# A change to a kernel

A Trainium2 kernel in raw Bass. Each change is traced through the code before it is run; then its result is given, and at the end why.

## The inputs

From the reference program:

~~~python
kernel_name = 'mk_adaln_d1_jaxref_r8_da27e5'
~~~

The reference program's inputs, by name, type and shape:

~~~text
L0_attn_x: float32 [32, 256, 128]
L0_attn_in_proj_w: float32 [256, 128]
L0_attn_in_proj_b: float32 [256]
L0_attn_conv_w: float32 [128, 1, 4]
L0_attn_conv_b: float32 [128]
L0_attn_A_log: float32 [128, 32]
L0_attn_B_w: float32 [32, 128]
L0_attn_B_b: float32 [32]
L0_attn_C_w: float32 [32, 128]
L0_attn_C_b: float32 [32]
L0_attn_dt_w: float32 [128, 128]
L0_attn_dt_b: float32 [128]
L0_attn_out_w: float32 [128, 128]
L0_attn_out_b: float32 [128]
L0_attn_ln_g: float32 [128]
L0_attn_ln_beta: float32 [128]
L0_ffn_Wg: float32 [128, 8]
L0_ffn_Wu: float32 [8, 128, 256]
L0_ffn_Wd: float32 [8, 256, 128]
L0_ffn_W1: float32 [128, 256]
L0_ffn_W2: float32 [256, 128]
L0_c: float32 [32, 128]
L0_wmod: float32 [128, 768]
~~~

## The kernel

This version passes the check below. Parts that the changes do not touch are left out, as marked.

~~~python
from contextlib import ExitStack
import numpy as np
import concourse.bass as bass
from concourse import mybir
F32 = mybir.dt.float32
BF16 = mybir.dt.bfloat16
U32 = mybir.dt.uint32
ALU = mybir.AluOpType
ACT = mybir.ActivationFunctionType
NB, L, D, N, K = 32, 256, 128, 32, 4
F, E, MOD = 256, 8, 6
P = 128
T = 16
TOK = T * NB
NT = TOK // P
SPT = P // NB
CH = L // T
BQ = P // N
BG = NB // BQ
HT = T // 2
COLS = P // NB
FT = F // P
EX = E + 1
ROWS = 32
HALVES = 2
HG = BG // HALVES
HBUF = 2
BATCHES, PER = 4, 4
TILES = (2 * TOK - E) // P + E
SIZES = [min(PER, TILES - m * PER) for m in range(BATCHES)]
SLOTS = TILES * P
SHARED = BATCHES
TAKES = 2
FAR = 1.0e9
CLIP, EPS = 10.0, 1e-5
DT_MIN, DT_MAX, DT_IN_MAX = 0.001, 0.2, 20.0
GATE_MIN = 0.25
UPS = [(2, SHARED), (8, 0), (9, 1), (12, 2), (13, 3)]
DECAYS_AT = [(0, 1, 0, 0, 4), (1, 1, 0, 4, 12), (2, 1, 0, 12, 14), (4, 1, 0, 14, 19), (5, 1, 0, 19, 23), (6, 1, 0, 23, N),
             (7, 0, 1, 0, 6), (8, 0, 1, 6, 10), (10, 0, 1, 10, 15), (11, 0, 1, 15, 22), (12, 0, 1, 22, 26), (14, 0, 1, 26, N)]
EXP_TABLE_AT = (4, 10, 14)
WORK = [
# ... lines 43 to 59 left out
STAGES = ("norm", "prep", "scan", "post", "ffn", "moe")
LAG = {"norm": -2, "prep": -1, "scan": 0, "post": 1, "ffn": 2, "moe": 3}
USES = {s: sum(u[2] == s for u in WORK) for s in STAGES}
ROUNDS = range(-2, CH)
TAIL = ("down3", "turn_y", "proj", "turn2", "logits")
DENSE = (CH - 2, CH - 1)
ORDER = [(q, e) for q in DENSE for e in range(EX)]
def active(stage, c):
    return 0 <= c - LAG[stage] < CH
def work_before(c):
    return sum(USES[s] * min(max(c - LAG[s], 0), CH) for s in STAGES)
def work_count(name, c):
    if c == CH:
        return work_before(CH) + 1 + TAIL.index(name)
    n = 0
    for _, _, stage, use in WORK:
        n += active(stage, c)
        if use == name:
            return work_before(c) + n
    raise KeyError(name)
def up_place(m, c):
    return len(UPS) * (c - LAG["ffn"]) + [batch for _, batch in UPS].index(m)
def up_of(n):
    return UPS[n % len(UPS)][1], n // len(UPS) + LAG["ffn"]
def down_round(m, c):
    return c + (m == 3)
def weights_loaded(m, q):
    return 16 * (sum(SIZES[m % 2::2]) * q + sum(SIZES[m % 2:m + 1:2]))
def macros(body):
    for c in ROUNDS:
        body(c)
def adaln_block(nc, x, in_w, in_b, conv_w, conv_b, a_log, b_w, b_b, c_w, c_b, dt_w, dt_b, out_w, out_b,
                ln_g, ln_beta, wg, w_ffn, c_t, wmod, out, slots_in, slots_out):
    ctx = ExitStack()
    with ctx:
        def sb(name, shape, dt=F32):
            return ctx.enter_context(nc.sbuf_tensor(name, shape, dt))
        def ps(name, shape):
            return ctx.enter_context(nc.psum_tensor(name, shape, F32))
        def sem(name):
            return ctx.enter_context(nc.semaphore(name))
# ... lines 101 to 124 left out
        scale_b = sb("scale_b", [P, 1, D])
        gate_b = sb("gate_b", [P, 1, D])
        b_b_row = sb("b_b_row", [P, N])
        row_mask = sb("row_mask", [P, ROWS])
# ... lines 129 to 190 left out
        shares = sb("shares", [P, 2, TAKES, NT])
        xg = sb("xg", [P, 2, PER, D])
        xg_t = sb("xg_t", [P, PER * P])
        yo = sb("yo", [P, 2, PER, D])
        yg = sb("yg", [P, TAKES, NT, D])
        base = sb("base", [P, 2, NT, D])
        hid = sb("hid", [P, HBUF, FT, TOK])
        w_dense = decay[:, 0:E * (F + FT * D) // (N * BQ), :, :].rearrange("p g n b -> p (g n b)")\
            .rearrange("p (e f) -> p e f", e=E)
        pick = counts[:, 0:TAKES * NT, :].rearrange("p (i j) e -> p i j e", i=TAKES)
        cw = starts[:, 0:NT, :]
        wmod_sb = hid[:, 0, :, :].rearrange("p f t -> p (f t)")[:, 0:MOD * D]
        gate_t = hid[:, 1, 0, :].rearrange("p (i d) -> p i d", i=4)
        scan_ps = ps("scan_ps", [P, BG // 2, 4 * D])
        y_ps = ps("y_ps", [P, NT, D])
        up_ps = [ps(f"up_ps{f}", [P, TOK]) for f in range(FT)]
# ... lines 207 to 278 left out
        dense_gelu = [sem(f"dense_gelu{f}") for f in range(FT)]
        dense_full = sem("dense_full")
        dense_read = sem("dense_read")
        pick_step = sem("pick_step")
        last_step = sem("last_step")
        base_step = sem("base_step")
        final_step = sem("final_step")
        stored = sem("stored")
        block = ctx.enter_context(nc.Block())
        params = [(in_w_sb[:, :], in_w), (in_b_sb[:, :], in_b), (conv_w_sb[:, :], conv_w), (conv_b_sb[:, :], conv_b),
# ... lines 289 to 291 left out
                  (cond[:, :], c_t), (wmod_sb[:, :], wmod)]
        x_steps = x.rearrange("b (c j t) d -> c t b j d", c=CH, t=SPT)
        out_steps = out.rearrange("b (c j t) d -> c t b j d", c=CH, t=SPT)
        LOADS = 16 * (SPT + 1)
        MOVES = 16 * SPT
        GATHERS = 16 * TAKES * NT
        def rows(t):
            return slice(t * NB, (t + 1) * NB)
        def dense_bank(n, f):
            return up_ps[f][:, :] if n % 2 == 0 else scan_ps[:, 2 + f, :]
        def at_step(k):
            return [u[1:] for u in WORK if u[0] == k]
        @block.sync
        def _(sp):
            def load_x(q):
                for t in range(SPT):
                    sp.dma_start(x_in[rows(t), 0:NT, :], x_steps[q, t]).then_inc(x_loaded, 16)
                ahead = min(q + 1, CH - 1) if isinstance(q, int) else q + 1
                sp.dma_start(x_in[rows(0), NT, :], x_steps[ahead, 0][:, 0, :]).then_inc(x_loaded, 16)
            for i, (dst, src) in enumerate(params):
                if i % 2 == 0:
# ... lines 313 to 317 left out
            for dst in slots_in:
                for m in range(0, TILES, 2 * PER):
                    n = min(2 * PER, TILES - m)
                    sp.dma_start(dst[m * P:(m + n) * P, :].rearrange("(u p) d -> p u d", p=P),
                                 xg[:, :, :, :].rearrange("p s u d -> p (s u) d")[:, 0:n, :]).then_inc(zeroed, 16)
            def find_experts(q, m):
                return [sp.value_load(expert[0:1, q % 2, s:s + 1], min_val=0, max_val=E - 1)
                        for s in range(m * PER, m * PER + SIZES[m])]
            def load_weights(m, q, experts):
                if m < 2 and q >= 1:
                    sp.wait_ge(work_full, work_count(f"down{m + 2}", q + 1 + m))
                if m >= 2:
                    sp.wait_ge(work_full, work_count(f"down{m - 2}", q + 2))
                for u in range(SIZES[m]):
                    sp.dma_start(w_batch[:, m % 2, u, :],
                                 w_ffn[bass.ds(experts[m * PER + u] + 1, 1)].rearrange("o p f -> (o p) f"))\
                      .then_inc(w_loaded[m % 2], 16)
            def load_slots(m, q):
                if m < 2 and q >= 1:
                    sp.wait_ge(work_full, work_count(f"turnx{m + 2}", q + 1))
                if m >= 2:
                    sp.wait_ge(work_full, work_count(f"turnx{m - 2}", q + 2))
                sp.dma_start(xg[:, m % 2, 0:SIZES[m], :],
                             slots_in[q % 2][m * PER * P:(m * PER + SIZES[m]) * P, :].rearrange("(u p) d -> p u d", p=P))\
                  .then_inc(xg_loaded[m % 2], 16)
            def store_slots(m, q):
                sp.wait_ge(work_read, work_count(f"down{m}", down_round(m, q + 2)))
                if m < 2 and q >= 2:
                    sp.wait_ge(gathered, GATHERS * (q - 1))
                sp.dma_start(slots_out[q % 2][m * PER * P:(m * PER + SIZES[m]) * P, :].rearrange("(u p) d -> p u d", p=P),
                             yo[:, m % 2, 0:SIZES[m], :]).then_inc(yo_stored[m % 2], 16)
            def store_out(q):
                for t in range(SPT):
                    sp.dma_start(out_steps[q, t], base[rows(t), q % 2, :, :]).then_inc(stored, 16)
            def body(c):
                norm, prep, scan, post, ffn, moe = (active(s, c) for s in STAGES)
                if moe:
                    store_slots(2, c - 3)
                    store_slots(3, c - 3)
                if ffn:
                    q = c - 2
                    sp.wait_ge(expert_done, q + 1)
                    experts = find_experts(q, 0)
                    load_weights(0, q, experts)
                    experts += find_experts(q, 1)
                    sp.wait_ge(scattered, GATHERS * (q + 1))
                    load_slots(0, q)
                    load_slots(1, q)
                    load_weights(1, q, experts)
                    experts += find_experts(q, 2) + find_experts(q, 3)
                    load_slots(2, q)
                    load_slots(3, q)
                    load_weights(2, q, experts)
                    load_weights(3, q, experts)
                if scan:
                    if c >= 1:
                        sp.wait_ge(x2_step, 3 * c)
                    for t in range(SPT):
                        sp.dma_start(x_res[rows(t), :, :], x_steps[c, t]).then_inc(x_res_loaded, 16)
                if ffn:
                    store_slots(0, c - 2)
                    store_slots(1, c - 2)
                if c == CH - 1:
                    sp.wait_ge(decay_turned, HALVES * (T * c + SPT))
                    for e in range(E):
                        sp.dma_start(w_dense[:, e, :], w_ffn[e + 1]).then_inc(dense_in, 16)
                if 0 < c + 3 < CH:
                    sp.wait_ge(xn_done, (NT + 1) * (c + 3))
                    load_x(c + 3)
                if moe:
                    q = c - 3
                    sp.wait_ge(final_step, 2 * (q + 1))
                    store_out(q)
            macros(body)
            q = CH - 3
            store_slots(2, q)
            store_slots(3, q)
            sp.wait_ge(final_step, 2 * (q + 1))
            store_out(q)
            sp.wait_ge(stored, MOVES * (q + 1))
            sp.wait_ge(final_step, 2 * (q + 2))
            store_out(q + 1)
            sp.wait_ge(last_step, 2)
            store_out(q + 2)
            sp.wait_ge(stored, MOVES * CH)
        CONSTS = 3 + 1 + 3
        CLIPPED = 3 + 1 + 5 + E + 2 + E * PER + TILES + 1
        SCALED = CLIPPED + 3
        @block.gpsimd
        def _(pool):
            nc.gpsimd.memset(ident[:, :], 0.0).then_inc(ident_set, 1)
            nc.gpsimd.memset(row_mask[:, :], 0.0).then_inc(ident_set, 1)
            pool.wait_ge(ident_set, 2)
            nc.gpsimd.affine_select(out=ident[:, :], in_=ident[:, :], compare_op=ALU.not_equal, fill=1.0, base=0,
                                    pattern=[[-1, P]], channel_multiplier=1).then_inc(diag_set, 1)
            for i in range(P // ROWS):
                pool.wait_ge(diag_set, i + 1)
                nc.gpsimd.affine_select(out=row_mask[:, :], in_=row_mask[:, :], compare_op=ALU.not_equal, fill=1.0,
                                        base=-i * ROWS, pattern=[[-1, ROWS]], channel_multiplier=1).then_inc(diag_set, 1)
            pool.wait_ge(diag_set, P // ROWS + 1)
            nc.gpsimd.memset(ones[:, :], 1.0).then_inc(ident_set, 1)
            pool.wait_ge(ident_set, 3)
            nc.gpsimd.affine_select(out=tri[:, :], in_=ones[:, :], compare_op=ALU.is_gt, fill=0.0, base=0,
                                    pattern=[[1, P]], channel_multiplier=-1).then_inc(diag_set, 1)
            pool.wait_ge(set_up, CONSTS)
            def settle():
                pool.wait_ge(started, 1)
            def inverse_root(var, ve, rstd, n, mv_done, ve_done, rstd_done, q, per):
                pool.wait_ge(mv_done, per * (q + 1))
                nc.gpsimd.tensor_tensor(ve[:, :], var, eps_t[:, 0:1].broadcast_to([P, n]), ALU.add).then_inc(ve_done, 1)
                pool.wait_ge(ve_done, q + 1)
                nc.gpsimd.tensor_tensor(rstd[:, :], ve[:, :], minus_half[:, 0:1].broadcast_to([P, n]),
                                        ALU.pow).then_inc(rstd_done, 1)
            def b_tile(half, i, q):
                if i == 0:
                    pool.wait_ge(b_kept, q + 1)
                    if q >= 1:
                        pool.wait_ge(added, HALVES * (T * (q - 1) + HT * (half + 1)))
                j = 2 * half + i
                last = nc.gpsimd.tensor_tensor(
                    b_rows[:, j, :, :, :],
                    b_tok[:, j, :].unsqueeze(1).unsqueeze(3).broadcast_to([P, ROWS // BQ, N, BQ]),
                    row_mask[:, :].rearrange("p (a b) -> p a b", b=BQ).unsqueeze(2).broadcast_to([P, ROWS // BQ, N, BQ]),
                    ALU.mult)
                if i == 1:
                    last.then_inc(rows_done[half], 1)
            def make_dtx(q):
                pool.wait_ge(dt_done, q + 1)
                if q >= 1:
                    pool.wait_ge(work_full, work_count("dtx1", q - 1))
                nc.gpsimd.tensor_tensor(dtx[:, :], dt[:, q % 2, :], xs[:, :], ALU.mult).then_inc(dtx_done, 1)
            def gather(q, i, tiles=range(NT)):
                for j in tiles:
                    nc.gpsimd.indirect_dma_start(
                        yg[:, i, j, :], None, slots_out[q % 2][:, :],
                        bass.IndirectOffsetOnAxis(ap=place[:, q % 2, i * NT + j:i * NT + j + 1], axis=0))\
                      .then_inc(gathered, 16)
            def body(c):
                norm, prep, scan, post, ffn, moe = (active(s, c) for s in STAGES)
                later = not isinstance(c, int)
                for k in range(T):
                    if k == 0 and scan:
                        b_tile(1, 0, c)
                        b_tile(1, 1, c)
                    if k == 1 and prep and c >= 0:
                        q = c + 1
                        pool.wait_ge(work_read, work_count("xc", c))
                        if later or q >= 1:
                            pool.wait_ge(xs_done, q)
                        n = (K + K) * q
                        for tap in range(K):
                            dst = cv if tap == 0 else scratch
                            if tap == 1 and q >= 1:
                                pool.wait_ge(dt_done, q)
# ... lines 472 to 524 left out
                    if k == 9 and ffn:
                        q = c - 2
                        pool.wait_ge(x2_step, 3 * (q + 1))
                        pool.wait_ge(base_step, 2 * q + 1)
                        nc.gpsimd.tensor_tensor(base[:, q % 2, :, :], base[:, q % 2, :, :], x2[:, :, :],
                                                ALU.add).then_inc(base_step, 1)
                    if k == 10:
# ... lines 532 to 575 left out
                    if k == 15 and moe:
                        q = c - 3
                        pool.wait_ge(weighed, q + 1)
                        pool.wait_ge(base_step, 2 * (q + 1))
                        nc.gpsimd.tensor_tensor(yg[:, 0, :, :], yg[:, 0, :, :], gate_b[:, :, :].broadcast_to([P, NT, D]),
                                                ALU.mult).then_inc(final_step, 1)
                        pool.wait_ge(final_step, 2 * q + 1)
                        nc.gpsimd.tensor_tensor(base[:, q % 2, :, :], base[:, q % 2, :, :], yg[:, 0, :, :],
                                                ALU.add).then_inc(final_step, 1)
            macros(body)
# ... lines 586 to 591 left out
            pool.wait_ge(base_step, 2 * (q - 1) + 1)
            nc.gpsimd.tensor_tensor(base[:, (q - 1) % 2, :, :], base[:, (q - 1) % 2, :, :], x2[:, :, :],
                                    ALU.add).then_inc(base_step, 1)
            inverse_root(mv2[:, :, 1], ve2, rstd2, NT, mv2_done, ve2_done, rstd2_done, q, NT)
# ... lines 596 to 615 left out
            pool.wait_ge(base_step, 2 * (q - 1))
            nc.gpsimd.tensor_tensor(yg[:, 0, :, :], yg[:, 0, :, :], gate_b[:, :, :].broadcast_to([P, NT, D]),
                                    ALU.mult).then_inc(final_step, 1)
            pool.wait_ge(final_step, 2 * (q - 2) + 1)
            nc.gpsimd.tensor_tensor(base[:, (q - 2) % 2, :, :], base[:, (q - 2) % 2, :, :], yg[:, 0, :, :],
                                    ALU.add).then_inc(final_step, 1)
            pool.wait_ge(dense_read, EX)
            nc.gpsimd.tensor_tensor(xg[:, 0, :, :], xg[:, 0, :, :], gate_b[:, :, :].broadcast_to([P, NT, D]),
                                    ALU.mult).then_inc(final_step, 1)
            pool.wait_ge(final_step, 2 * (q - 1) + 1)
            nc.gpsimd.tensor_tensor(base[:, (q - 1) % 2, :, :], base[:, (q - 1) % 2, :, :], xg[:, 0, :, :],
                                    ALU.add).then_inc(final_step, 1)
            pool.wait_ge(x2_step, 3 * (q + 1))
            pool.wait_ge(base_step, 2 * q + 1)
            nc.gpsimd.tensor_tensor(base[:, q % 2, :, :], base[:, q % 2, :, :], x2[:, :, :],
                                    ALU.add).then_inc(base_step, 1)
        @block.scalar
        def _(act):
# ... lines 634 to 641 left out
            def settle():
                act.wait_ge(started, 1)
            def exp_table():
                act.preload_act_table_set("natural_log_exp_and_others")
            def full(name, c):
                act.wait_ge(work_full, work_count(name, c))
            def decays(half, q, n0, n1):
                if n0 == 0:
                    act.wait_ge(dt_done, q + 1)
                    if not isinstance(q, int) or q >= 1:
                        act.wait_ge(decay_turned, HALVES * (T * (q - 1) + HT * (half + 1)))
                for n in range(n0, n1):
                    tokens = slice(half * HT * NB, (half + 1) * HT * NB)
                    groups = slice(half * HT * BG, (half + 1) * HT * BG)
                    nc.scalar.activation(decay[:, groups, n, :], dt[:, q % 2, tokens].rearrange("p (g b) -> p g b", b=BQ), ACT.Exp,
                                         scale=neg_a[:, n:n + 1]).then_inc(decay_made[half], 1)
            def gelu(m, c):
                n = up_place(m, c)
                width = TOK if m == SHARED else SIZES[m] * P
                for f in range(FT):
                    act.wait_ge(up_done[f], n + 1)
                    if f == 0 and n >= HBUF:
                        old, at = up_of(n - HBUF)
                        act.wait_ge(work_full, work_count(f"down{old}", down_round(old, at)))
                    nc.scalar.activation(hid[:, n % HBUF, f, 0:width], up_ps[f][:, 0:width], ACT.Gelu).then_inc(gelu_done[f], 1)
            def keep_slots(m, c):
                full(f"turnx{m}", c)
                n = up_place(m, c)
                if n >= 1:
                    act.wait_ge(up_done[FT - 1], n)
                nc.scalar.activation(xg_t[:, 0:SIZES[m] * P], work[:, 0:SIZES[m] * P], ACT.Copy).then_inc(work_read, 1)
            def keep_down(m, c):
                full(f"down{m}", c)
                n = 2 * (c - (3 if m == 3 else 2)) + m // 2
                if n >= 1:
                    act.wait_ge(yo_stored[m % 2], 16 * n)
                nc.scalar.activation(yo[:, m % 2, 0:SIZES[m], :].rearrange("p u d -> p (u d)"), work[:, 0:SIZES[m] * D],
                                     ACT.Copy).then_inc(work_read, 1)
            def dtx_half(half, q):
                if not isinstance(q, int) or q >= 1:
                    act.wait_ge(added, HALVES * (T * (q - 1) + HT * (half + 1)))
                nc.scalar.activation(dtx_tok[:, 2 * half:2 * half + 2, :],
                                     work[:, 0:2 * D].rearrange("p (j d) -> p j d", d=D), ACT.Copy).then_inc(work_read, 1)
            def body(c):
                norm, prep, scan, post, ffn, moe = (active(s, c) for s in STAGES)
                for k in range(T):
# ... lines 688 to 706 left out
                    if k == 3 and prep:
# ... lines 708 to 712 left out
                        for i in range(P // ROWS):
                            last = nc.scalar.activation(
                                xs[:, :].rearrange("p (j i s b) -> p i j s b", j=NT, i=P // ROWS, s=SPT)[:, i],
                                cv[:, :].rearrange("p (j s i b) -> p i j s b", j=NT, i=P // ROWS, s=SPT)[:, i],
                                ACT.Silu, bias=conv_b_sb[:, 0:1])
                        last.then_inc(xs_done, 1)
# ... lines 719 to 725 left out
                                             bias=in_b_sb[:, 1:2]).then_inc(work_read, 1)
                    if k == 5 and prep:
                        q = c + 1
                        act.wait_ge(work_read, work_count("dt", c))
                        nc.scalar.activation(dt_raw[:, :], dt_raw[:, :], ACT.Exp).then_inc(dt_exp_done, 1)
                        act.wait_ge(dt_exp_done, q + 1)
                        nc.scalar.activation(dt_raw[:, :], dt_raw[:, :], ACT.Ln, bias=1.0).then_inc(dt_log_done, 1)
                    if k == 5 and scan:
                        full("dtx1", c)
                        dtx_half(1, c)
                    if k == 7 and ffn:
                        q = c - 2
                        act.wait_ge(gap_done, q + 1)
                        nc.scalar.activation(rt[:, 1, :], rt[:, 0, :], ACT.Exp).then_inc(gap_exp, 1)
                    if k == 8 and ffn:
                        keep_slots(0, c)
                    if k == 9 and ffn:
                        gelu(0, c)
                        keep_slots(1, c)
                    if k == 10 and ffn:
                        gelu(1, c)
                    if k == 11 and ffn:
                        keep_down(0, c)
                        keep_slots(2, c)
                    if k == 12 and ffn:
                        keep_down(1, c)
                    if k == 13 and ffn:
                        keep_slots(3, c)
                        gelu(2, c)
                    if k == 13 and prep:
                        full("dtx0", c)
                        dtx_half(0, c + 1)
                    if k == 14 and ffn:
                        gelu(3, c)
                    if k == 14 and post:
                        full("turn2", c)
                        nc.scalar.activation(h2_t[:, :], work[:, :], ACT.Copy).then_inc(work_read, 1)
                    if k == 15 and norm:
                        full("turn", c)
                        nc.scalar.activation(h_t[:, 0:TOK], work[:, :], ACT.Copy).then_inc(work_read, 1)
                    if k in EXP_TABLE_AT and (c >= 0 or prep and k == EXP_TABLE_AT[0]):
                        exp_table()
                    for at, half, lag, n0, n1 in DECAYS_AT:
                        if at == k and (prep if lag else scan):
                            decays(half, c + lag, n0, n1)
            macros(body)
            def dense_gelus(n):
                if n == 0:
                    act.wait_ge(work_full, work_count("down2", CH - 1))
                elif n == 1:
                    act.wait_ge(work_full, work_count("down3", CH))
                else:
                    act.wait_ge(dense_full, n - 1)
                for f in range(FT):
                    act.wait_ge(dense_up[f], n + 1)
                    nc.scalar.activation(hid[:, n % HBUF, f, :], dense_bank(n, f), ACT.Gelu).then_inc(dense_gelu[f], 1)
            def gap(q):
                act.wait_ge(gap_done, q + 1)
                nc.scalar.activation(rt[:, 1, :], rt[:, 0, :], ACT.Exp).then_inc(gap_exp, 1)
            act.wait_ge(y_done, T * CH)
            act.wait_ge(work_full, work_count("turn_y", CH - 1))
            nc.scalar.activation(y_tok[:, :, :], y_ps[:, :, :], ACT.Copy).then_inc(y_kept, 1)
            keep_down(3, CH)
            gap(CH - 2)
            for n, (q, e) in enumerate(ORDER):
                if (q, e) == (CH - 1, 0):
                    full("turn2", CH)
                    act.wait_ge(dense_up[FT - 1], n)
                    nc.scalar.activation(h2_t[:, :], work[:, :], ACT.Copy).then_inc(work_read, 1)
                dense_gelus(n)
                if (q, e) == (CH - 1, 1):
                    exp_table()
                    gap(CH - 1)
        @block.vector
        def _(dve):
            nc.vector.memset(x_in[:, NT, :], 0.0).then_inc(set_up, 1)
            nc.vector.memset(c_diag[:, :, :], 0.0).then_inc(diag_clear, 1)
            nc.vector.memset(xg[:, :, :, :], 0.0).then_inc(cleared, 1)
            nc.vector.memset(edge[:, 0, :], 1.0).then_inc(set_up, 1)
            dve.wait_ge(diag_set, P // ROWS + 1)
            nc.vector.tensor_reduce(group_mask[:, :], row_mask[:, :].rearrange("p (a b) -> p b a", b=BQ),
                                    mybir.AxisListType.X, ALU.add).then_inc(set_up, 1)
            dve.wait_ge(set_up, 3)
            nc.vector.memset(edge[:, 0, CH - 1:CH], 0.0).then_inc(set_up, 1)
            nc.vector.memset(eps_t[:, :], EPS).then_inc(set_up, 1)
            nc.vector.memset(minus_half[:, :], -0.5).then_inc(set_up, 1)
            nc.vector.memset(zero_t[:, :], 0.0).then_inc(set_up, 1)
            nc.vector.memset(xc[:, 0:2 * NB], 0.0).then_inc(set_up, 1)
            nc.vector.memset(state[:, 1, :], 0.0).then_inc(set_up, 1)
            for e in range(E):
                nc.vector.memset(iota_e[:, 0, e:e + 1], float(e)).then_inc(set_up, 1)
            nc.vector.memset(hot[:, TAKES * NT, :], 0.0).then_inc(set_up, 1)
            nc.vector.memset(limits[:, :, :, :], FAR).then_inc(set_up, 1)
            n = 3 + 1 + 5 + E + 2
            dve.wait_ge(set_up, n)
            for e in range(1, E + 1):
                for i in range(PER):
                    nc.vector.memset(limits[:, e, 0:e, i:i + 1], float(i * P)).then_inc(set_up, 1)
            for i in range(TILES):
                nc.vector.memset(iota_s[:, i, :], float(i)).then_inc(set_up, 1)
            n += E * PER + TILES + 1
            def moments(src, bn, mv, tiles, mv_done):
                for j in range(tiles):
                    nc.vector.bn_stats(bn[:, j, :], src[:, j, :])
                nc.vector.drain()
                for j in range(tiles):
                    nc.vector.bn_aggr(mv[:, j, :], bn[:, j, :]).then_inc(mv_done, 1)
            def normalise(dst, src, mv, rstd, tiles, done):
                for j in range(tiles):
                    nc.vector.tensor_scalar(dst[:, j, :], src[:, j, :], mv[:, j, 0:1], rstd[:, j:j + 1],
                                            ALU.subtract, ALU.mult).then_inc(done, 1)
            dve.wait_ge(x_loaded, LOADS)
            moments(x_in, bn1, mv1, NT + 1, mv1_done)
            dve.wait_ge(params_in, 16 * len(params))
            nc.vector.tensor_scalar(neg_a[:, :], neg_a[:, :], -5.0, 2.0, ALU.max, ALU.min).then_inc(set_up, 1)
            dve.wait_ge(a_exp, 1)
            nc.vector.tensor_scalar(neg_a[:, :], neg_a[:, :], -1.0, None, ALU.mult).then_inc(set_up, 1)
            n += 1
            dve.wait_ge(rstd1_done, 1)
            normalise(h, x_in, mv1, rstd1, NT + 1, xn_done)
            dve.wait_ge(mod_ready, 1)
            sa, ca, ga, sb_ = (up_ps[0][:, i * D:(i + 1) * D] for i in range(4))
            cb, gb = (up_ps[1][:, i * D:(i + 1) * D] for i in range(2))
            nc.vector.tensor_copy(shift_a[:, 0, :], sa).then_inc(set_up, 1)
            nc.vector.tensor_scalar(scale_a[:, 0, :], ca, 1.0, None, ALU.add).then_inc(set_up, 1)
            nc.vector.tensor_copy(shift_b[:, 0, :], sb_).then_inc(set_up, 1)
            nc.vector.tensor_scalar(scale_b[:, 0, :], cb, 1.0, None, ALU.add).then_inc(set_up, 1)
            n += 4
            for g, dst in ((ga, gate_t[:, 3, :]), (gb, gate_b[:, 0, :])):
                dve.wait_ge(set_up, n)
                nc.vector.tensor_scalar(gate_t[:, 0, :], g, -1.0, None, ALU.mult).then_inc(set_up, 1)
                nc.vector.tensor_scalar(gate_t[:, 1, :], g, 0.0, 2.0, ALU.is_ge, ALU.mult).then_inc(set_up, 1)
                dve.wait_ge(set_up, n + 2)
                nc.vector.tensor_tensor(gate_t[:, 0, :], g, gate_t[:, 0, :], ALU.max).then_inc(set_up, 1)
                nc.vector.tensor_scalar(gate_t[:, 1, :], gate_t[:, 1, :], -1.0, None, ALU.add).then_inc(set_up, 1)
                dve.wait_ge(set_up, n + 4)
                nc.vector.scalar_tensor_tensor(out=dst, in0=gate_t[:, 0, :], scalar=GATE_MIN, in1=gate_t[:, 1, :],
                                               op0=ALU.max, op1=ALU.mult).then_inc(set_up, 1)
                n += 5
            dve.wait_ge(set_up, n)
            nc.vector.tensor_tensor(gate_g[:, 0, :], gate_t[:, 3, :], g_row[:, :], ALU.mult).then_inc(set_up, 1)
            dve.wait_ge(set_up, n + 1)
            nc.vector.tensor_tensor(gate_beta[:, 0, :], gate_t[:, 3, :], beta_row[:, :], ALU.mult).then_inc(started, 1)
            def settle():
                dve.wait_ge(started, 1)
            def full(name, c):
                dve.wait_ge(work_full, work_count(name, c))
            def first_convolution():
                dve.wait_ge(work_read, work_count("xc", -1))
                nc.vector.tensor_scalar(cv[:, :], xc[:, 0:TOK], conv_w_sb[:, 0:1], None, ALU.mult).then_inc(conv_step, 1)
                for tap in range(1, K):
                    dve.wait_ge(conv_step, 2 * tap - 1)
                    if tap == K - 1:
                        dve.wait_ge(work_read, work_count("xc_next", -1))
                    nc.vector.scalar_tensor_tensor(out=cv[:, :], in0=xc[:, tap * NB:tap * NB + TOK],
                                                   scalar=conv_w_sb[:, tap:tap + 1], in1=cv[:, :],
                                                   op0=ALU.mult, op1=ALU.add).then_inc(conv_step, 2)
                dve.wait_ge(conv_step, 2 * K - 1)
                nc.vector.tensor_scalar(xc[:, 0:2 * NB], xc[:, TOK:TOK + 2 * NB], 0.0, None, ALU.add).then_inc(conv_step, 1)
            def c_diagonal(half):
                nc.vector.scalar_tensor_tensor(
                    out=c_diag[:, half * HT * BG:(half + 1) * HT * BG, 0:BQ],
                    in0=work[:, 0:HT * NB].rearrange("p (g b) -> p g b", b=BQ), scalar=c_b_col[:, 0:1],
                    in1=group_mask[:, :].unsqueeze(1).broadcast_to([P, HT * BG, BQ]),
                    op0=ALU.add, op1=ALU.mult).then_inc(work_read, 1)
            def half_of(i):
                return scan_ps[:, i * HG // 2:(i + 1) * HG // 2, 0:2 * D]
            def rows_of_state(k, i):
                return state[:, k % 2, i * HG * D:(i + 1) * HG * D].rearrange("p (a d) -> p a d", d=2 * D)
            def decay_state(k, c):
                n = T * c + k
                for i in range(HALVES):
                    dve.wait_ge(decay_turned, HALVES * n + i + 1)
                    if not isinstance(c, int) or n >= 1:
                        dve.wait_ge(state_done, HALVES * (n - 1) + i + 1)
                    nc.vector.tensor_tensor(half_of(i), half_of(i), rows_of_state(k + 1, i), ALU.mult).then_inc(decayed, 1)
            def clip_state(k, c):
                n = T * c + k
                for i in range(HALVES):
                    dve.wait_ge(added, HALVES * n + i + 1)
                    if i == 0 and (not isinstance(c, int) or n >= 2):
                        dve.wait_ge(y_done, n - 1)
                    nc.vector.tensor_scalar(rows_of_state(k, i), half_of(i), -CLIP, CLIP, ALU.max,
                                            ALU.min).then_inc(state_done, 1)
            def body(c):
                norm, prep, scan, post, ffn, moe = (active(s, c) for s in STAGES)
                for k in range(T):
# ... lines 913 to 958 left out
                    if k == 8 and ffn:
                        q = c - 2
                        full(f"down{SHARED}", c)
                        if q >= 2:
                            dve.wait_ge(stored, MOVES * (q - 1))
                        nc.vector.tensor_tensor(base[:, q % 2, :, :], work[:, :].rearrange("p (j d) -> p j d", d=D),
                                                gate_b[:, :, :].broadcast_to([P, NT, D]), ALU.mult).then_inc(base_step, 1)
                        dve.wait_ge(base_step, 2 * q + 1)
                        nc.vector.sem_inc(work_read, 1)
# ... lines 968 to 1042 left out
            ROUTE = 4
            def keep_down(m, c):
                full(f"down{m}", c)
                n = 2 * (c - 2) + m // 2
                if n >= 1:
                    dve.wait_ge(yo_stored[m % 2], 16 * n)
                nc.vector.tensor_copy(yo[:, m % 2, :, :].rearrange("p u d -> p (u d)"), work[:, :]).then_inc(work_read, 1)
            def find_top(q):
                nc.vector.drain()
                for j in range(NT):
                    nc.vector.max(top_v[:, j, :], lg[:, j, :])
                nc.vector.drain()
                nc.vector.tensor_tensor(rt[:, 0, :], top_v[:, :, 1], top_v[:, :, 0], ALU.subtract).then_inc(gap_done, 1)
            def find_index(q):
                for j in range(NT):
                    nc.vector.max_index(top_i[:, j, :], top_v[:, j, :], lg[:, j, :]).then_inc(index_done, 1)
            def mark_taken(q):
                dve.wait_ge(index_done, NT * (q + 1))
                nc.vector.tensor_copy(top_f[:, :, :], top_i[:, :, 0:2]).then_inc(route_step, 1)
                dve.wait_ge(route_step, ROUTE * q + 1)
                if q >= 1:
                    dve.wait_ge(rank_made, q)
                for i in range(TAKES):
                    nc.vector.tensor_tensor(hot[:, i * NT:(i + 1) * NT, :], iota_e[:, :, :].broadcast_to([P, NT, E]),
                                            top_f[:, :, i:i + 1].broadcast_to([P, NT, E]), ALU.is_equal).then_inc(hot_done, 1)
            def share(q):
                dve.wait_ge(gap_exp, q + 1)
                n = ROUTE * q
                nc.vector.tensor_scalar(rt[:, 2, :], rt[:, 1, :], 1.0, None, ALU.add).then_inc(route_step, 1)
                dve.wait_ge(route_step, n + 2)
                nc.vector.reciprocal(shares[:, q % 2, 0, :], rt[:, 2, :]).then_inc(route_step, 1)
                dve.wait_ge(route_step, n + 3)
                nc.vector.tensor_tensor(shares[:, q % 2, 1, :], rt[:, 1, :], shares[:, q % 2, 0, :],
                                        ALU.mult).then_inc(route_step, 1)
            G = TAKES * NT
            RANK = 5
            def take_counts(q):
                dve.wait_ge(rank_made, q + 1)
                nc.vector.tensor_copy(counts[:, :, :], up_ps[1][:, 0:(G + 1) * E].rearrange("p (g e) -> p g e", e=E))\
                  .then_inc(rank_read, 1)
# ... lines 1083 to 1105 left out
            def find_experts(q):
                n = 2 * q
                nc.vector.tensor_tensor(beyond[:, :, :], ends[:, 1:E + 1].unsqueeze(1).broadcast_to([P, TILES, E]),
                                        iota_s[:, :, :].broadcast_to([P, TILES, E]), ALU.is_le).then_inc(expert_step, 1)
                dve.wait_ge(expert_step, n + 1)
                nc.vector.tensor_reduce(expert_f[:, :], beyond[:, :, :], mybir.AxisListType.X, ALU.add).then_inc(expert_step, 1)
                dve.wait_ge(expert_step, n + 2)
                if q >= 2:
                    dve.wait_ge(w_loaded[1], weights_loaded(BATCHES - 1, q - 2))
                nc.vector.tensor_scalar(expert[:, q % 2, :], expert_f[:, :], float(E - 1), None, ALU.min).then_inc(expert_done, 1)
            def weigh_first(q):
                dve.wait_ge(gathered, GATHERS * (q + 1))
                nc.vector.tensor_tensor(yg[:, 0, :, :], yg[:, 0, :, :],
                                        shares[:, q % 2, 0, :].unsqueeze(2).broadcast_to([P, NT, D]), ALU.mult)\
                  .then_inc(half_weighed, 1)
            def weigh_second(q):
                dve.wait_ge(half_weighed, q + 1)
                for j in range(NT):
                    last = nc.vector.scalar_tensor_tensor(
                        out=yg[:, 0, j, :], in0=yg[:, 1, j, :], scalar=shares[:, q % 2, 1, j:j + 1], in1=yg[:, 0, j, :],
                        op0=ALU.mult, op1=ALU.add)
                last.then_inc(weighed, 1)
            macros(body)
            def top(q):
                full("logits", q + 1)
                nc.vector.tensor_copy(lg[:, :, :], work[:, 0:NT * E].rearrange("p (j e) -> p j e", e=E)).then_inc(work_read, 1)
                find_top(q)
                find_index(q)
            def weights_of(q):
                dve.wait_ge(index_done, NT * (q + 1))
                nc.vector.tensor_copy(top_f[:, :, :], top_i[:, :, 0:2]).then_inc(route_step, 1)
                share(q)
                n = (TAKES + TAKES + 1) * (q - DENSE[0])
                for i in range(TAKES):
                    nc.vector.tensor_tensor(pick[:, i, :, :], iota_e[:, :, :].broadcast_to([P, NT, E]),
                                            top_f[:, :, i:i + 1].broadcast_to([P, NT, E]), ALU.is_equal).then_inc(pick_step, 1)
                dve.wait_ge(pick_step, n + TAKES)
                dve.wait_ge(route_step, ROUTE * (q + 1))
                for i in range(TAKES):
                    nc.vector.tensor_tensor(pick[:, i, :, :], pick[:, i, :, :],
                                            shares[:, q % 2, i, :].unsqueeze(2).broadcast_to([P, NT, E]),
                                            ALU.mult).then_inc(pick_step, 1)
                dve.wait_ge(pick_step, n + 2 * TAKES)
                nc.vector.tensor_tensor(cw[:, :, :], pick[:, 0, :, :], pick[:, 1, :, :], ALU.add).then_inc(pick_step, 1)
            def read_dense(n):
                q, e = ORDER[n]
                bank = scan_ps[:, n % 2, :].rearrange("p (j d) -> p j d", d=D)
                acc = xg[:, q % 2, :, :]
                dve.wait_ge(dense_full, n + 1)
                if e == 0:
                    dve.wait_ge(stored, MOVES * (q - 1))
                    nc.vector.tensor_tensor(base[:, q % 2, :, :], bank, gate_b[:, :, :].broadcast_to([P, NT, D]),
                                            ALU.mult).then_inc(base_step, 1)
                    dve.wait_ge(base_step, 2 * q + 1)
                    nc.vector.sem_inc(dense_read, 1)
                elif e == 1:
                    dve.wait_ge(pick_step, (TAKES + TAKES + 1) * (q - DENSE[0] + 1))
                    nc.vector.tensor_tensor(acc, bank, cw[:, :, 0:1].broadcast_to([P, NT, D]), ALU.mult)\
                      .then_inc(dense_read, 1)
                else:
                    dve.wait_ge(dense_read, n)
                    for j in range(NT):
                        last = nc.vector.scalar_tensor_tensor(out=acc[:, j, :], in0=bank[:, j, :],
                                                              scalar=cw[:, j, e - 1:e], in1=acc[:, j, :],
                                                              op0=ALU.mult, op1=ALU.add)
                    last.then_inc(dense_read, 1)
            q = CH - 1
            top(q - 1)
            full("turn_y", CH)
            for j in range(NT):
                tokens = slice(j * P, (j + 1) * P)
                last = nc.vector.tensor_tensor(
                    yz[:, tokens].rearrange("p (s g b) -> p s g b", g=COLS, b=BQ),
                    work[:, tokens].rearrange("p (g s b) -> p s g b", g=COLS, b=BQ),
                    z_act[:, q % 2, tokens].rearrange("p (s g b) -> p s g b", g=COLS, b=BQ), ALU.mult)
            last.then_inc(work_read, 1)
            weights_of(q - 1)
            read_dense(0)
            full("proj", CH)
            dve.wait_ge(h_res_done, q + 1)
            dve.wait_ge(x2_step, 3 * q)
            nc.vector.tensor_tensor(o[:, :, :].rearrange("p j d -> p (j d)"), work[:, :],
                                    h_res[:, q % 2, :], ALU.add).then_inc(work_read, 1)
            dve.wait_ge(work_read, work_count("proj", CH))
            moments(o, bn2, mv2, NT, mv2_done)
            dve.wait_ge(rstd2_done, q + 1)
            normalise(o, o, mv2, rstd2, NT, on_done)
            read_dense(1)
            read_dense(2)
            dve.wait_ge(x2_step, 3 * (q + 1))
            moments(x2, bn3, mv3, NT, mv3_done)
            read_dense(3)
            dve.wait_ge(rstd3_done, q + 1)
            dve.wait_ge(work_full, work_count("turn2", CH - 1))
            dve.wait_ge(scattered, GATHERS * (q - 1))
            normalise(h2, x2, mv3, rstd3, NT, n2_done)
            for e in (4, 5, 6):
                read_dense(e)
            weigh_first(q - 2)
            read_dense(7)
            weigh_second(q - 2)
            read_dense(8)
            top(q)
            weights_of(q)
            for e in range(EX):
                read_dense(EX + e)
            dve.wait_ge(dense_read, 2 * EX)
            nc.vector.tensor_tensor(xg[:, q % 2, :, :], xg[:, q % 2, :, :], gate_b[:, :, :].broadcast_to([P, NT, D]),
                                    ALU.mult).then_inc(last_step, 1)
            dve.wait_ge(last_step, 1)
            dve.wait_ge(base_step, 2 * (q + 1))
            nc.vector.tensor_tensor(base[:, q % 2, :, :], base[:, q % 2, :, :], xg[:, q % 2, :, :],
                                    ALU.add).then_inc(last_step, 1)
        @block.tensor
        def _(pe):
            pe.wait_ge(cond_ready, 1)
            nc.tensor.matmul(up_ps[0][:, :], cond[:, :], wmod_sb[:, 0:4 * D], start=True, stop=True)
            nc.tensor.matmul(up_ps[1][:, 0:2 * D], cond[:, :], wmod_sb[:, 4 * D:], start=True, stop=True).then_inc(mod_ready, 1)
            pe.wait_ge(started, 1)
            pe.wait_ge(diag_set, 1)
            def free_work(name, c):
                count = work_count(name, c) - 1
                if not isinstance(c, int) or count >= 1:
                    pe.wait_ge(work_read, count)
            def place_of(k, g):
                return k // SPT * P + g // 2 * ROWS + k % SPT * BG + g % 2 * BQ
            def turn_decays(k, q):
                n = T * q + k
                if k % HT == 0:
                    pe.wait_ge(decay_made[k // HT], N * (q + 1))
                for i in range(HALVES):
                    if not isinstance(q, int) or n >= 1:
                        pe.wait_ge(state_done, HALVES * (n - 1) + i + 1)
                    for g in range(i * HG, (i + 1) * HG):
                        at = place_of(k, g)
                        last = nc.tensor.matmul(scan_ps[:, g // 2, g % 2 * D:(g % 2 + 1) * D],
                                                decay[:, at // BQ, :, :].rearrange("p n b -> p (n b)"), ident[:, :],
                                                start=(g % 2 == 0), stop=True, is_transpose=True, skip_group_check=True)
                    last.then_inc(decay_turned, 1)
            def add_inputs(k, q):
                n = T * q + k
                if k == 0:
                    pe.wait_ge(work_read, work_count("dtx0", q - 1))
                    pe.wait_ge(rows_done[0], q + 1)
                if k == HT:
                    pe.wait_ge(work_read, work_count("dtx1", q))
                    pe.wait_ge(rows_done[1], q + 1)
                j = k // SPT
                for i in range(HALVES):
                    pe.wait_ge(decayed, HALVES * n + i + 1)
                    for g in [*range(i * HG, (i + 1) * HG, 2), *range(i * HG + 1, (i + 1) * HG, 2)]:
                        strip = slice(g // 2 * ROWS, (g // 2 + 1) * ROWS)
                        at = k % SPT * BG + g % 2 * BQ
                        last = nc.tensor.matmul(scan_ps[:, g // 2, g % 2 * D:(g % 2 + 1) * D],
                                                b_rows[strip, j, at // BQ, :, :].rearrange("p n b -> p (n b)"),
                                                dtx_tok[strip, j, :], start=False, stop=True, skip_group_check=True)
                    last.then_inc(added, 1)
            def read_out(k, q):
                n = T * q + k
                pe.wait_ge(state_done, HALVES * (n + 1))
                if k == 0:
                    pe.wait_ge(work_read, work_count("c0", q - 1))
                    if not isinstance(q, int) or q >= 1:
                        pe.wait_ge(y_kept, q)
                if k == HT:
                    pe.wait_ge(work_read, work_count("c1", q))
                blocks = c_diag[:, :, :].rearrange("p g b -> p (g b)")
                for g in range(BG):
                    tile, place = g % COLS, k % SPT * (BG // COLS) + g // COLS
                    at = place_of(k, g) // BQ * NB - place * BQ
                    last = nc.tensor.matmul(y_ps[rows(tile), k // SPT, :], blocks[:, at:at + NB],
                                            state[:, k % 2, g * D:(g + 1) * D], start=(place == 0),
                                            stop=(place == NB // BQ - 1))
                last.then_inc(y_done, 1)
            def turn(src, tiles):
                for i, j in enumerate(tiles):
                    last = nc.tensor.transpose(work[:, i * P:(i + 1) * P], src(j), ident[:, :])
                return last
            def use(name, c):
                free_work(name, c)
                if name in ("dtx0", "dtx1"):
                    q = c + 1 if name == "dtx0" else c
                    pe.wait_ge(dtx_done, q + 1)
# ... lines 1289 to 1316 left out
                elif name[:5] == "turnx":
                    m = int(name[5])
                    q = c - 2
                    pe.wait_ge(xg_loaded[m % 2], 16 * (2 * q + m // 2 + 1))
                    last = turn(lambda j: xg[:, m % 2, j, :], range(SIZES[m]))
                elif name == "proj":
                    for j in range(NT):
# ... lines 1324 to 1343 left out
            def uses(k, place, c):
                for where, stage, name in at_step(k):
                    if where == place and active(stage, c):
                        use(name, c)
# ... lines 1348 to 1403 left out
            def dense_products(n):
                q, e = ORDER[n]
                if n == 0:
                    for f in range(FT):
# ... lines 1408 to 1419 left out
            def dense_down(n):
                q, e = ORDER[n]
                w = w_shared if e == 0 else w_dense[:, e - 1, :]
                if n < 2:
                    pe.wait_ge(state_done, HALVES * T * CH)
                else:
                    pe.wait_ge(dense_read, n - 1)
                for f in range(FT):
                    pe.wait_ge(dense_gelu[f], n + 1)
                for j in range(NT):
                    for f in range(FT):
                        last = nc.tensor.matmul(scan_ps[:, n % 2, j * D:(j + 1) * D], hid[:, n % HBUF, f, j * P:(j + 1) * P],
                                                w[:, F + f * D:F + (f + 1) * D], start=(f == 0), stop=(f == FT - 1))
                last.then_inc(dense_full, 1)
            read_out(T - 1, CH - 1)
            use("down3", CH)
# ... lines 1436 to 1439 left out
            use("proj", CH)
            for n in range(2, EX):
                dense_products(n)
                dense_down(n - 1)
            use("turn2", CH)
            dense_down(EX - 1)
            dense_products(EX)
            dense_products(EX + 1)
            use("logits", CH)
            dense_down(EX)
            for n in range(EX + 2, 2 * EX):
                dense_products(n)
                dense_down(n - 1)
            dense_down(2 * EX - 1)
_INS = ["x", "in_w", "in_b", "conv_w", "conv_b", "a_log", "b_w", "b_b", "c_w", "c_b", "dt_w", "dt_b", "out_w",
        "out_b", "ln_g", "ln_beta", "wg", "w_ffn", "c_t", "wmod"]
def kernel(**inputs):
# ... lines 1457 to 1459 left out
    def rows_of(v):
        return np.broadcast_to(v, (P, v.shape[0]))
    laid = {
# ... lines 1463 to 1479 left out
        "w_ffn": np.concatenate([
            np.concatenate([g["ffn_W1"][None], g["ffn_Wu"]]),
            np.concatenate([g["ffn_W2"][None], g["ffn_Wd"]]).reshape(EX, FT, P, D).transpose(0, 2, 1, 3).reshape(EX, P, FT * D),
        ], axis=2),
        "c_t": np.tile(g["c"].T, (1, SPT)),
# ... lines 1485 to 1488 left out
    for name in _INS:
        a = np.ascontiguousarray(laid[name])
        arrays[f"in_{name}"] = a
        args.append(nc.dram_tensor(f"in_{name}", a.shape, mybir.dt.from_np(a.dtype), kind="ExternalInput").ap())
    args.append(nc.dram_tensor("out_y", (NB, L, D), F32, kind="ExternalOutput").ap())
    for name in ("slots_in", "slots_out"):
        args.append([nc.dram_tensor(f"{name}{i}", (SLOTS, D), F32, kind="Internal").ap() for i in range(2)])
# ... lines 1496 to 1499 left out
~~~

## The check

Each version is built for the chip and then run in the instruction-level simulator with its race detector on. The run must end, and the outputs must be finite and agree with the reference within bounds. A version can fail by a data race, a semaphore race, a deadlock, NaN or inf, wrong values, a read of memory that it has not written, or a refusal by the build. The simulator fills memory that was never written with NaN and refuses most reads of bytes that still belong to an earlier tile. The race detector takes semaphore waits and drains, with what follows from them, as order. Queue order serves between TensorE's matmuls and transposes, except in the row-tile case below; on another engine it does not order a compute instruction's write after an earlier compute instruction's read, whatever the distance. It also counts as data races, when nothing orders them, two engines on one PSUM bank and 32-partition quadrant, reads included; two matmuls from different row tiles of one tiling mode into one bank and quadrant; and two Pool instructions in which different Q7 cores both read or both write the same 16 partitions, the cores being counted from each operand's start partition. A wait on an engine's compute instruction covers its earlier compute instructions. Most reads of SBUF or PSUM bytes last written under another tensor's name are refused, padding included.

## Change 1, to the kernel above

~~~diff
--- before.py
+++ after.py
@@ -397,8 +397,9 @@
             sp.wait_ge(stored, MOVES * (q + 1))
             sp.wait_ge(final_step, 2 * (q + 2))
             store_out(q + 1)
-            sp.wait_ge(last_step, 2)
-            store_out(q + 2)
+            sp.wait_ge(last_step, 6)
+            for t in range(0, SPT, 2):
+                sp.dma_start(out_steps[q + 2, t], base[rows(t), (q + 2) % 2, :, :]).then_inc(stored, 16)
             sp.wait_ge(stored, MOVES * CH)
         CONSTS = 3 + 1 + 3
         CLIPPED = 3 + 1 + 5 + E + 2 + E * PER + TILES + 1
@@ -793,6 +794,9 @@
                     act.wait_ge(dense_up[FT - 1], n)
                     nc.scalar.activation(h2_t[:, :], work[:, :], ACT.Copy).then_inc(work_read, 1)
                 dense_gelus(n)
+            act.wait_ge(last_step, 6)
+            for t in range(1, SPT, 2):
+                act.dma_start(out_steps[CH - 1, t], base[rows(t), (CH - 1) % 2, :, :]).then_inc(stored, 16)
                 if (q, e) == (CH - 1, 1):
                     exp_table()
                     gap(CH - 1)
@@ -1207,15 +1211,25 @@
             read_dense(8)
             top(q)
             weights_of(q)
-            for e in range(EX):
+            for e in range(EX - 2):
                 read_dense(EX + e)
-            dve.wait_ge(dense_read, 2 * EX)
-            nc.vector.tensor_tensor(xg[:, q % 2, :, :], xg[:, q % 2, :, :], gate_b[:, :, :].broadcast_to([P, NT, D]),
-                                    ALU.mult).then_inc(last_step, 1)
-            dve.wait_ge(last_step, 1)
+            acc, total = xg[:, q % 2, :, :], base[:, q % 2, :, :]
+            dve.wait_ge(dense_read, 2 * EX - 2)
+            nc.vector.tensor_tensor(acc, acc, gate_b[:, :, :].broadcast_to([P, NT, D]), ALU.mult).then_inc(last_step, 1)
             dve.wait_ge(base_step, 2 * (q + 1))
-            nc.vector.tensor_tensor(base[:, q % 2, :, :], base[:, q % 2, :, :], xg[:, q % 2, :, :],
-                                    ALU.add).then_inc(last_step, 1)
+            for n in (2 * EX - 2, 2 * EX - 1):
+                e = ORDER[n][1]
+                bank = scan_ps[:, n % 2, :].rearrange("p (j d) -> p j d", d=D)
+                dve.wait_ge(last_step, 1 + 2 * (n - 2 * EX + 2))
+                nc.vector.tensor_tensor(total, total, acc, ALU.add).then_inc(last_step, 1)
+                dve.wait_ge(dense_full, n + 1)
+                dve.wait_ge(last_step, 2 + 2 * (n - 2 * EX + 2))
+                for j in range(NT):
+                    last = nc.vector.scalar_tensor_tensor(out=acc[:, j, :], in0=bank[:, j, :], scalar=cw[:, j, e - 1:e],
+                                                          in1=gate_b[:, 0, :], op0=ALU.mult, op1=ALU.mult)
+                last.then_inc(last_step, 1)
+            dve.wait_ge(last_step, 5)
+            nc.vector.tensor_tensor(total, total, acc, ALU.add).then_inc(last_step, 1)
         @block.tensor
         def _(pe):
             pe.wait_ge(cond_ready, 1)
~~~

### Trace

1. The diff, hunk by hunk.
 - Sync tail: the wait on `last_step` goes from 2 to 6, and `store_out(q + 2)` becomes DMAs for even t only. It touches `base` slot (q+2)%2, `out_steps` and `stored`.
 - Scalar tail: `act.wait_ge(last_step, 6)` and a loop of DMAs for odd t are inserted directly after `dense_gelus(n)`, at a shallower indentation. The lines `if (q, e) == (CH - 1, 1):`, `exp_table()` and `gap(CH - 1)` keep their old indentation below them. It touches `stored`, `gap_exp` and the activation table.
 - Vector tail: the last two `read_dense` calls are replaced by a two-trip loop over `scan_ps` banks 0 and 1, `acc`, `total`, `cw` and `gate_b`, with `last_step` rising to 6.

2. Constants. CH = L // T = 256 // 16 = 16. EX = 9. SPT = P // NB = 4. MOVES = 64. DENSE = (14, 15), so ORDER has 18 entries, (14,0)..(14,8) and (15,0)..(15,8). The case (15, 1) is n = 10.

3. Sync hunk. At that point q = CH - 3 = 13, so q + 2 = 15 and the slot is 15 % 2 = 1. The sync queue stores t = 0, 2 and the scalar queue t = 1, 3. Together these are 4 DMAs and 64 increments, so chunk 15 still adds MOVES and `sp.wait_ge(stored, MOVES * CH)` asks for 1024, the full total of all chunks. Each DMA writes its own rows of the output. Could an earlier `stored` wait be met by the scalar queue's increments? The scalar ones come after `last_step` 6, and the last Vector wait on `stored`, `MOVES * (q - 1)` = 896 in `read_dense` with n = 9, comes before any `last_step` increment. That pairing adds no new ambiguity.

4. Operand legality for the scalar DMA. A DMA issued from ACT is a hardware-descriptor DMA by the Trainium skill's DMA page, SBUF to HBM with no cast, so it is legal there. `rows(t)` is defined before the engine blocks.

5. Vector hunk, numbers. The loop `for e in range(EX - 2)` runs n = 9..15. `dense_read` then stands at 9 + 7 = 16, and the new wait `dense_read, 2 * EX - 2` asks for 16. The first product with `gate_b` brings `last_step` to 1.
 - Trip n = 16: the wait is 1, the add gives 2; after `dense_full` 17 and wait 2, `acc` is rewritten from bank 0, giving 3.
 - Trip n = 17: the wait is 3, the add gives 4; after `dense_full` 18 and wait 4, `acc` is rewritten from bank 1, giving 5.
 - The final wait is 5 and the add gives 6.
 The counts match the two waits on 6.

6. Does the tensor engine still get its release? `dense_down(n)` waits `dense_read, n - 1`: for n = 16 that is 15 and for n = 17 it is 16. Both are reached by the shortened loop. Bank 0 was last read at n = 14 (increment 15) and bank 1 at n = 15 (increment 16), so each overwrite follows its read.

7. Operands and values of the new instruction. `bank[:, j, :]` is the only PSUM input, `gate_b[:, 0, :]` is in SBUF, and `cw[:, j, e - 1:e]` is a per-partition scalar; e is 7 and 8. The result is bank · cw · gate, which is what gating the full sum would have added. `total` gets gated experts 1..6, then 7, then 8. `base` is complete after `base_step` 32, which is waited for before the first add. Within a trip the rewrite of `acc` waits for the add that reads it. Pool's tail uses slot (q-1)%2 = 0 of `base` and `xg[:, 0]`, while this code uses slot 1. The arithmetic and ordering of this hunk hold.

8. Scalar hunk, control flow. The inserted `act.wait_ge(last_step, 6)` is at the level of `for n, (q, e) in enumerate(ORDER):`, so that loop now ends at `dense_gelus(n)`. The next loop is `for t in range(1, SPT, 2):`, and its body holds the DMA and then the old `if (q, e) == (CH - 1, 1):`. Is this syntactically valid? Yes: the `if` has the depth of the DMA line, and q and e keep their values from the finished loop. Those values are (15, 8).

9. When does the `if` fire? For t = 1 and t = 3 it compares (15, 8) with (15, 1), which is false both times. So `exp_table()` and `gap(CH - 1)` are never emitted. Even a true test would have put them behind the wait for `last_step` 6.

10. Who needs `gap(15)`? It holds `nc.scalar.activation(rt[:, 1, :], rt[:, 0, :], ACT.Exp).then_inc(gap_exp, 1)`. The increments to `gap_exp` are: in `body`, at k == 7 with ffn active, c = 2..15 gives q = 0..13, which is 14 increments; then `gap(CH - 2)` makes 15. No other printed line increments it. The scalar regions left out of the print (688 to 706, 708 to 712, 719 to 725) are unseen, but the passing count of one per chunk, with wait `gap_exp, q + 1`, is fully met by the printed calls.

11. The consumer: Vector calls `top(q)` and `weights_of(q)` with q = 15. `weights_of` calls `share(15)`, whose first line is `dve.wait_ge(gap_exp, q + 1)`, that is 16. The semaphore stays at 15. Vector stops here, before `read_dense(9)`, with `dense_read` at 9.

12. The other engines then. `dense_down(9)` and `dense_down(10)` need `dense_read` 8 and 9, which are present; `dense_down(11)` needs 10 and never starts. Scalar runs into `dense_gelus(13)`, which needs `dense_full` 12, while only 0..10 completed (11), so it stalls there at the latest. Sync waits on `last_step` 6, still 0. Lines of `dense_products` are left out, but they are unlikely to raise `gap_exp` from the tensor queue.

13. Does some other fault come first? The new stores and the new Vector loop lie behind the blocked wait, so none of their accesses happens. Up to that wait the only difference in executed work is the missing table preload and Exp; the Gelu products before it are unchanged. The build sees legal instructions.

14. Weighing. The rewritten Vector tail and the split store are consistent by steps 3 to 7. The misplaced insertion detaches `gap(CH - 1)` from the ORDER loop, and `gap_exp` ends one short of 16 on every schedule. The forecast is a hang: Vector waits in `share(15)`, and tensor, scalar and sync queue up behind it.

Verdict before the run: it deadlocks (chance of passing: 2 in 100).

### Result

The version deadlocked.

~~~text
DeadlockException: Deadlock detected!
simulate(): machine quiescent with 11 timeline(s) still parked — deadlock:
  Core 0: DVE is stuck at I-13548 (TensorScalarPtr, kernel.py:1075): gap_exp (Sem153) is 15 and must be >= 16. Everything found on this core that adds to it has run; ACT I-8242 (Activation, kernel.py:785) is the last in program order.
  Core 0: SP is stuck at I-4016 (DMACopy, kernel.py:402): last_step (Sem184) is 0 and must be >= 6. DVE I-13600 (TensorTensor, kernel.py:1218) would add 1, but comes 39 instructions after I-13548, where DVE is stuck; 5 more instructions would add to it.
  Core 0: PL is stuck at I-5903 (TensorTensor, kernel.py:631): base_step (Sem185) is 30 and must be >= 31. DVE I-13563 (TensorTensor, kernel.py:1161) would add 1, but comes 10 instructions after I-13548, where DVE is stuck; 1 more instruction would add to it.
  Core 0: ACT is stuck at I-8312 (EventSemaphore, just before kernel.py:782): dense_full (Sem181) is 11 and must be >= 12. PE I-24262 (Matmult, kernel.py:1445) would add 1, but
~~~

## Trying a fix

Steps 8 to 11 found it: DVE holds `gap_exp` at 15 against 16 because the Scalar insertion took `gap(CH - 1)` out of the ORDER loop. The call must return there, ahead of the stores. The other complete lines trail this wait; ACT's is cut off.

~~~diff
--- before.py
+++ after.py
@@ -795,10 +795,10 @@
                     nc.scalar.activation(h2_t[:, :], work[:, :], ACT.Copy).then_inc(work_read, 1)
                 dense_gelus(n)
+                if (q, e) == (CH - 1, 1):
+                    exp_table()
+                    gap(CH - 1)
             act.wait_ge(last_step, 6)
             for t in range(1, SPT, 2):
                 act.dma_start(out_steps[CH - 1, t], base[rows(t), (CH - 1) % 2, :, :]).then_inc(stored, 16)
-                if (q, e) == (CH - 1, 1):
-                    exp_table()
-                    gap(CH - 1)
         @block.vector
         def _(dve):
~~~

At n = 10 the Exp raises `gap_exp` to 16, so `share(15)` proceeds and `last_step` can reach 6. The new exposure is the split store: Sync's wait for `stored` 896 does not count Scalar's increments. Those follow Vector's own wait for 896 in `read_dense(9)`, hence the counted stores, so no semaphore race is expected. The Vector tail has not run yet, but its waits order each reuse of `acc` and `total`; left-out lines remain a small risk. Chance of passing: 90 in 100.

The patched version passed the check.

The run confirms the patch: it passed the check, though the patched version was not run on a chip. It cures the fault by returning `exp_table()` and `gap(CH - 1)` to the `ORDER` loop, ahead of the stores. Nothing of the change is given up: the split store and the new Vector tail remain. They passed together, and no run tested either hunk alone.

## Why change 1 failed

A wait for at least a count can complete only if enough increments are emitted and can run before it; no schedule makes up a missing one. The rule follows from the code and the message. Before the change the `if` stood inside the `ORDER` loop, where (15, 1) does occur. A chip would hang too: the Trainium skill's page on debugging hangs names unsatisfiable semaphore waits as a cause.

The trace in hindsight. The forecast of a hang was right, and steps 8 to 11 decided it. Step 12's stall of Scalar, with `dense_full` at 11 against 12, is the printed figure. Steps 12 and 14 leave out Pool, which the message shows stuck behind Vector too, with `base_step` at 30 against 31.

Step 7 is false in "Pool's tail uses slot (q-1)%2 = 0 of `base`": Pool also adds into `base[:, (q - 2) % 2, :, :]` and `base[:, q % 2, :, :]`, which with q = 15 are slot 1. Vector's wait for `base_step` 32 comes before its adds and covers both.

Step 3 weighed only Vector's wait on `stored` and passed over Sync's own wait for 896. Scalar's increments are not ordered after that wait, but they are ordered after the increments it counted, which is enough.

Step 10 rested partly on left-out scalar lines, and its list of them omits 634 to 641; the message's value of 15, with everything found that adds to `gap_exp` already run, settles that doubt. Step 12 also touched the left-out `dense_products`. The pass of the patched version bears out, for the checker, the conclusions of steps 3 to 7 that the split store and the new Vector loop are sound.

To carry over. When lines are inserted at a shallower indentation in the middle of a loop body, check which loop the lines below now belong to and which values their conditions see, then recount every semaphore those lines raise against its last wait.
